# A change to a kernel

A Trainium2 kernel in raw Bass. Each change is traced through the code before it is run; then its result is given, and at the end why.

## The inputs

From the reference program:

~~~python
kernel_name = 'mk_conv_preact_d2_conv_nchw256_8bf67e'
~~~

The reference program's inputs, by name, type and shape:

~~~text
x: float32 [8, 256, 64, 64]
L0_conv_w_off: float32 [27, 256, 3, 3]
L0_conv_b_off: float32 [27]
L0_conv_w_conv: float32 [256, 2304]
L1_conv_g1: float32 [1, 256, 1, 1]
L1_conv_mem_kv: float32 [2, 4, 32, 4]
L1_conv_w_qkv: float32 [384, 256]
L1_conv_w_out: float32 [256, 128]
L1_conv_b_out: float32 [256]
L1_conv_g2: float32 [1, 256, 1, 1]
~~~

## The kernel

This version passes the check below. Parts that the changes do not touch are left out, as marked.

~~~python
from collections import namedtuple
from contextlib import ExitStack
import concourse.bass as bass
import numpy as np
from concourse import mybir
NI, C, H, W = 8, 256, 64, 64
HW = H * W
P = 128
NH = C // P
KK = 9
R = 3
QR, QC = 8, 16
# ... lines 13 to 19 left out
NB = H // PR
# ... lines 21 to 25 left out
TAPS = [(0, 1), (2, 3), (4, 5), (6, 7), (8,)]
NF = len(TAPS)
NJ = MB * NT
NS = 3
XR = H + R
PADR = H + 2
SX, SA = 16.0, 16.0
SW = 256.0
HEADS, DH = 4, 32
HID = HEADS * DH
MEM = 4
CH = 512
NC = HW // CH
RC = CH // W
UP = 256
NU = HW // UP
AHEAD = 4
EPS = 1e-5
XW = (RC + 2) * W
Plan = namedtuple("Plan", "stats gap at space")
INLINE, ALONE = Plan(17, 5, 60, 16), Plan(0, 1, 14, 7)
LAST_STEP = 14
def tables():
    p = np.arange(P)
    t = {}
    t["ident16"] = np.eye(P, dtype=np.float16)
    t["ident32"] = np.eye(P, dtype=np.float32)
    t["ones32"] = np.ones((P, P), np.float32)
    per = C // 32
    t["group_mean"] = ((p[:, None] // per == p[None] // per) / per).astype(np.float32)
    t["head_mask"] = (p[:, None] // DH == p[None] // DH).astype(np.float32)
    sel = np.zeros((P, 2, P), np.float32)
    for j in range(4):
        for k in range(KK):
            for e in range(NE):
                sel[32 * j + k, 0, k * NE + e] = 1
                sel[32 * j + 2 * KK + k, 1, k * NE + e] = 1
            sel[32 * j + KK + k, 0, 64 + k] = 1
            sel[32 * j + k, 0, 96 + k] = 1
    t["spread"] = sel
    sy = np.zeros((P, KK, PR, P), np.float16)
# ... lines 67 to 93 left out
TABLES = ["ident16", "ident32", "ones32", "group_mean", "head_mask", "spread", "pick_y", "pick_x",
# ... lines 95 to 106 left out
def deform_attention(nc, ctx, ni, dram, out):
# ... lines 108 to 119 left out
    wt = sb("wt", [P, KK * NH, 2, C], f16)
    wofft = sb("wofft", [P, KK * NH, 2, 32], f16)
    wqkvt = sb("wqkvt", [P, NH, 3 * HID], f32)
    woutt = sb("woutt", [P, C], f32)
    ident16 = sb("ident16", [P, P], f16)
    ident32 = sb("ident32", [P, P], f32)
# ... lines 126 to 146 left out
    bout = sb("bout", [P, C], f32)
# ... lines 148 to 155 left out
    c1 = sb("c1", [P, 7, NB], f32)
    c2 = sb("c2", [P, 8, 16], f32)
    work = sb("work", [P, 29696], f32)
    def carve(at, n, dt):
        m = n if dt == f32 else n // 2
        v = work[:, at:at + m]
        return v if dt == f32 else v.bitcast(dt)
    xt = carve(0, 2 * NT * 512, f16).rearrange("p (u t c) -> p u t c", u=2, t=NT)
    A_AT = (3072, 9472)
    a_hl = [[carve(A_AT[n] + 1152 * s, KK * MP, f16).rearrange("p (k n) -> p k n", k=KK) for s in range(2)]
            for n in range(2)]
    off_hl = [carve(5376 + CH // 2 * n, CH, f16) for n in range(2)]
    offs = carve(17408, HW, f32)
    t_abs = carve(11776, 512, f32)
    a_full = carve(12288, 512, f32)
    NSB = NH * MB * KK * RP
    S = [[carve(12800 + 2304 * (2 * n + s), NSB, f16).rearrange("p (h u k n) -> p h u k n", h=NH, u=MB, k=KK)
          for s in range(2)] for n in range(2)]
    xs = [carve(22016 + NH * XW * n, NH * XW, f32).rearrange("p (h n) -> p h n", h=NH) for n in range(2)]
    xp = [carve(24576 + NH * XW * n, 2 * NH * XW, f16).rearrange("p (s h n) -> p s h n", s=2, h=NH) for n in range(2)]
    stage = [carve(27136 + 512 * n, 1024, f16) for n in range(2)]
    r_hat, r_sig, r_d = (carve(28160 + CH * n, CH, f32) for n in range(3))
    far_py, far_px, far_m, far_hx, far_t, far_a = (carve(9472 + GK * P * n, GK * P, f32) for n in range(6))
    far_hl = [carve(9472 + 6 * GK * P + GK * P // 2 * n, GK * P, f16) for n in range(2)]
    kv = carve(9472, NB * (2 * HID + 1), f32).rearrange("p (t e) -> p t e", e=2 * HID + 1)
    q_soft = carve(17696, HW, f32)
    an = [carve(at, 1024, f32).rearrange("p (h n) -> p h n", h=NH) for at in (21792, 22816)]
# ... lines 183 to 189 stand in the diff
    kred = carve(28576, 128, f32)
    kdiag = carve(28704, 128, f32)
    ctxn = carve(28832, 128, f32)
    ctxt = carve(28960, 128, f32)
    m2 = carve(29088, 256, f32)
    ekm = carve(29344, 8, f32)
    ekmt = carve(29352, 128, f32)
    wc_raw = x[:, :, :].rearrange("p h n -> p (h n)")[:, 0:NH * KK * C].rearrange("p (h n) -> p h n", h=NH)
    wc_hl = [carve(9472 + 2304 * n, 4608, f16).rearrange("p (h n) -> p h n", h=NH) for n in range(2)]
    wo_raw = x[:, :, :].rearrange("p h n -> p (h n)")[:, 4608:4608 + KK * C]
    wo_hl = [carve(14080 + 1152 * n, KK * C, f16) for n in range(2)]
    wq_raw = work[:, 0:3 * C].rearrange("p (a c) -> p a c", a=3)
    wu_raw = work[:, 1024:1024 + NH * HID].rearrange("p (a c) -> p a c", a=NH)
    bank = [ctx.enter_context(nc.psum_tensor(f"bank{n}", [P, 512], f32)) for n in range(8)]
    xtd = nc.dram_tensor("xt_scratch", (ni * XR + R, W, 2 * C), f16, kind="Internal").ap()
    S_ = {}
    def s(name):
        if name not in S_:
            S_[name] = sem(name)
        return S_[name]
# ... lines 210 to 216 stand in the diff
    BANK_F0, BANK_F1 = 6, 7
    BANK_U, BANK_T = (5, 6), 7
    BANK_FAR = (0, 1, 6)
    NWT = KK * NH * 4 // 8
    N_CONST = 22
    NWO = 5
    def stand(eng):
        eng.sem_inc(s(f"stood_{eng.engine.name}"), 1)
    def some_far(eng):
        eng.wait_ge(s("far_flag_ready"), 1)
        stand(eng)
        return eng.value_load(far_flag[0:1, 0:1], min_val=0, max_val=1) > 0
    def chunk_steps(plan, g):
        return [(c, g - plan.at - plan.space * c) for c in range(NC) if 0 <= g - plan.at - plan.space * c <= LAST_STEP]
    def front_end(plan):
        return plan.at + plan.space * (NC - 1) + LAST_STEP
    def statistics_at(plan, g):
# ... lines 234 to 240 left out
    def _(sp):
        for name, tile in (("ident16", ident16), ("ident32", ident32), ("ones32", ones32),
# ... lines 243 to 245 left out
            full = tile[tuple(slice(None) for _ in tile.shape)]
# ... lines 247 to 258 left out
        sp.dma_start(bout[:, :], dram["L1_conv_b_out"].rearrange("(o n) -> o n", o=1).to_broadcast([P, C])
# ... lines 260 to 264 left out
        for n in range(ni + 1):
            sp.dma_start(xtd[XR * n:XR * n + R, :, :].rearrange("r (a w) c -> (r a) (w c)", a=32),
                         vhat[0:R * 32, 0:2 * W * C // 32]).then_inc(s("zero_rows"), 16)
# ... lines 268 to 307 left out
        def front_alone(n, image):
            for g in range(front_end(ALONE) + 1):
                front(n, image, g, ALONE)
            scratch_written(n)
            stand(sp)
        sp.wait_ge(s("prepared"), 1)
        sp.wait_ge(s("zero_rows"), 16 * (ni + 1))
        front_alone(0, 0)
        for u in range(2):
            source_tiles(0, 0, u)
        for c in range(NC):
            load(0, c)
        def output(i, image, c):
            sp.wait_ge(s("y_ready"), i * NU + (c + 1) * (CH // UP) + OPEN)
            if i is not image:
                stand(sp)
            sp.dma_start(out[image].rearrange("h p n -> p h n")[:, :, c * CH:(c + 1) * CH],
                         x[:, :, c * CH:(c + 1) * CH]).then_inc(s(f"y_out{c}"), 16)
        def macros(i):
            last = i == ni - 1
            for g in range(NM * NJ + 1):
# ... lines 329 to 335 stand in the diff
                            load(i, c)
                for u, n in ((1, m), (0, m + 1)):
                    if j == NT * (1 - u) and 1 <= n <= (NM - 1 if last else NM):
                        sp.wait_ge(s("sampled"), (i * NM + n) * NJ + (u + 1) * NT)
                        if n == NM:
                            scratch_written(i + 1)
                        source_tiles(i + n // NM, n % NM, u)
                if not last:
                    n = i + 1
                    front(n, n, g, INLINE)
        for i in range(ni):
            macros(i)
        for c in range(NC):
            output(ni - 1, ni - 1, c)
        with sp.If(some_far(sp)):
            with sp.Fori(0, ni) as k:
                i = sp.snap(k + ni, min_val=ni, max_val=2 * ni)
# ... lines 353 to 369 left out
    def _(pool):
# ... lines 371 to 373 left out
        for name in OPENED2:
# ... lines 375 to 402 left out
    def gn_sums(layer, d, n):
# ... lines 404 to 410 left out
        d.inc(nc.vector.tensor_tensor(g[:, 1, :], mv[layer][:, :, 0], mv[layer][:, :, 0], ALU.mult))
        d.wait()
        nc.vector.tensor_tensor(g[:, 1, :], g[:, 1, :], mv[layer][:, :, 1], ALU.add).then_inc(s(f"gn_sums{layer}"), 1)
    def gn_variance(layer, d, n, means):
# ... lines 415 to 418 left out
        d.inc(nc.vector.tensor_tensor(g[:, 4, :], g[:, 2, :], g[:, 2, :], ALU.mult))
# ... lines 420 to 423 left out
    def gn_scale(layer, d, n):
# ... lines 425 to 428 left out
        d.inc(nc.vector.tensor_tensor(g[:, 7, :], g[:, 6, :], g[:, 6, :], ALU.mult))
        d.wait()
        d.inc(nc.vector.tensor_tensor(g[:, 7, :], g[:, 7, :], g[:, 4, :], ALU.mult))
        d.wait()
        d.inc(nc.vector.tensor_scalar(g[:, 7, :], g[:, 7, :], -0.5, 1.5, ALU.mult, ALU.add))
        d.wait()
        sc = SX if layer == 0 else 1.0
        d.inc(nc.vector.scalar_tensor_tensor(g[:, 9, :], g[:, 6, :], sc, g[:, 7, :], ALU.mult, ALU.mult))
        d.wait()
        d.inc(nc.vector.scalar_tensor_tensor(g[:, 10, :], g[:, 2, :], -1.0, g[:, 9, :], ALU.mult, ALU.mult))
# ... lines 439 to 441 left out
    def _(dve):
        d = Count(dve, s("dve_prep"))
        def scale_of(n, rows, raw, back):
# ... lines 445 to 452 left out
            d.inc(nc.vector.tensor_scalar(wall[:, n, 3:4], wall[:, n, 1:2], back, None, ALU.mult))
            d.wait()
            d.inc(nc.vector.tensor_scalar(wall[:, n, 2:3], wall[:, n, 2:3], SW, None, ALU.mult))
            d.wait()
        dve.wait_ge(s("wc_in"), 16)
        scale_of(0, slice(0, P), wc_raw, 1.0 / (SW * SX * SA))
        d.inc(nc.vector.tensor_scalar(wc_raw, wc_raw, wall[:, 0, 2:3], None, ALU.mult))
# ... lines 460 to 464 left out
        scale_of(1, slice(0, P), wo_raw, 1.0 / (SW * SX))
# ... lines 466 to 468 left out
        d.inc(nc.vector.tensor_scalar(wo_raw, wo_raw, wall[:, 1, 2:3], None, ALU.mult))
# ... lines 470 to 483 left out
        for a in range(3):
            for h in range(NH):
                n = a * NH + h
                dve.wait_ge(s("wa_ready"), n + 1)
                nc.vector.tensor_scalar(wqkvt[:, h, a * P:(a + 1) * P], bank[2 + n % 2][:, 0:P], g1[:, h:h + 1],
                                        float(C) ** 0.5, ALU.mult, ALU.mult).then_inc(s("wa_copied"), 1)
# ... lines 490 to 501 left out
        d.inc(nc.vector.tensor_scalar(bias_r[:, 1:2], bias_r[:, 1:2], 0.5, None, ALU.mult))
        d.inc(nc.vector.tensor_scalar(boff_half[:, :], boff_all[:, :], 0.5, None, ALU.mult))
# ... lines 504 to 508 left out
        ocn = Count(dve, s("dve_oc"))
# ... lines 510 to 514 left out
        def inside(c):
            return slice(W if c == 0 else 0, XW - W if c == NC - 1 else XW)
        def normalize(n, c):
            dve.wait_ge(s(f"xs_in{c % 2}"), (n * NC + (NC + c) // 2 + 1) * 16)
            for h in range(NH):
                v = xs[c % 2][:, h, inside(c)]
                nc.vector.tensor_scalar(v, v, gst[0][:, 9, h:h + 1], gst[0][:, 10, h:h + 1], ALU.mult,
                                        ALU.add).then_inc(s("xn_ready"), 1)
        def low_part(n, c, h):
            dve.wait_ge(s("xn_hi"), (n * NC + c) * NH + h + 1)
            hi, lo = (xp[c % 2][:, part, h, inside(c)] for part in range(2))
            if h == 0 and c in (0, NC - 1):
                edge = slice(0, W) if c == 0 else slice(XW - W, XW)
# ... lines 528 to 534 left out
        def offset_step(n, c, k):
            cols = slice(c * CH, (c + 1) * CH)
            if k == 10:
# ... lines 538 to 542 left out
                nc.vector.tensor_scalar(r_d[64:105, :], r_d[64:105, :], -8.0, SX, ALU.max, ALU.mult).then_inc(s("r_read"), 1)
# ... lines 544 to 550 left out
            if k == 12:
# ... lines 552 to 556 left out
                rd.inc(nc.vector.scalar_tensor_tensor(r_hat[0:63, :], r_sig[0:63, :], 1.0, r_hat[0:63, :], ALU.add,
                                                      ALU.mult))
# ... lines 559 to 567 left out
        def front(n, g, plan):
# ... lines 569 to 578 left out
            for c, k in chunk_steps(plan, g):
# ... lines 580 to 585 left out
                if k == 8 and isinstance(n, int):
                    dve.wait_ge(s("off_copied"), n * NC + c + 1)
                    nc.vector.scalar_tensor_tensor(off_hl[1], bank[BANK_F1][:, :], wall[:, 1, 3:4], off_hl[0], ALU.mult,
# ... lines 589 to 597 left out
        def coefficients(q, f):
            n = MP * len(TAPS[f])
            dve.wait_ge(s("a_lo"), q + OPEN)
            dve.wait_ge(s("hx_read"), q + 1 + 2)
            dve.wait_ge(s("hy_ready"), q + 1)
            nc.vector.scalar_tensor_tensor(a_full[:, 0:n], t_abs[:, 0:n], 1.0, bank[BANK_HY][:, 0:n],
                                           ALU.subtract, ALU.mult).then_inc(s("a_full"), 1)
        def coefficients_low(q, par, f):
# ... lines 606 to 608 left out
            nc.vector.scalar_tensor_tensor(lo, a_full[:, 0:n], 0.0, hi, ALU.max, ALU.subtract).then_inc(s("a_lo"), 1)
        def front_alone(n):
            for g in range(front_end(ALONE) + 1):
                front(n, g, ALONE)
# ... lines 613 to 620 left out
        def add_conv(i, m):
            dve.wait_ge(s("conv_done"), i * NM + m + 1 + 2)
            for h in range(NH):
                v = x[:, h, ds(m * MP, MP)]
                ins = nc.vector.scalar_tensor_tensor(v, bank[BANK_O][:, h * MP:(h + 1) * MP], wall[:, 0, 3:4], v,
                                                     ALU.mult, ALU.add)
            ins.then_inc(s("x1_ready"), 1)
            dve.wait_ge(s("x1_ready"), i * NM + m + 1 + OPEN)
            for h in range(NH):
                ins = nc.vector.bn_stats(st[1][:, h, ds(m, 1), :], x[:, h, ds(m * MP, MP)])
            ins.then_inc(s("st1_ready"), 1)
        O_STEPS = 2
        def output_step(i, n):
            if n < NU:
                at = i * NU + n
                cs = slice(2 * (n % 8), 2 * (n % 8) + 2)
                ocn.at(at * O_STEPS)
                dve.wait_ge(s("o_sqrt"), at + 1 + 2)
                ocn.inc(nc.vector.tensor_scalar(c1[:, 4, cs], c1[:, 3, cs], 1e-12 / float(C) ** 0.5, None, ALU.max))
# ... lines 640 to 653 stand in the diff
                    ins = nc.vector.scalar_tensor_tensor(v, bank[BANK_T][:, h * UP:(h + 1) * UP], g2[:, h:h + 1], v,
                                                         ALU.mult, ALU.add)
                ins.then_inc(s("y_ready"), 1)
        def macros(i):
            last = i == ni - 1
            if i > 0:
                for n in range(AHEAD):
                    output_step(i - 1, n)
            for g in range(NM * NJ):
                m, j = divmod(g, NJ)
                f, par = j // 2, m % 2
                if f < NF and (m + 1 < NM or not last):
                    if j % 2 == 0:
                        coefficients(group_of(i, m + 1) + f, f)
# ... lines 668 to 674 stand in the diff
                if i == ni - 2 and g == front_end(INLINE) + 1:
                    farthest()
                if i == ni - 2 and g == front_end(INLINE) + 4:
                    flag()
                if m >= 1 and j == NJ - 1:
                    if m % 2 == 1:
                        dve.wait_ge(s(f"x_in{m // 2}"), (i + 1) * 16)
                    add_conv(i, m - 1)
            add_conv(i, NM - 1)
        def far_image(i, far):
            def far_group(m, n, o):
                g = o // MB
                dve.wait_ge(s("far_spread"), n + 1)
                for k in range(GK):
                    cols = slice(k * P, (k + 1) * P)
                    for b, dst, ch in ((0, far_py, g * GK + k), (1, far_px, KK + g * GK + k)):
                        ins = nc.vector.scalar_tensor_tensor(dst[:, cols], bank[BANK_FAR[b]][:, cols], boff_all[:, ch:ch + 1],
# ... lines 692 to 694 left out
                nc.vector.scalar_tensor_tensor(far_hx, far_m, 1.0, far_hx, ALU.add, ALU.mult).then_inc(s("far_hx_ready"), 1)
                dve.wait_ge(s("far_hx_ready"), n + 1)
                stand(dve)
                with dve.Fori(0, NB) as q:
# ... lines 699 to 701 left out
                    nc.vector.tensor_tensor(far_a, far_t, far_hx, ALU.mult).then_inc(s("far_a"), 1)
# ... lines 703 to 724 left out
        def layer1(i):
# ... lines 726 to 731 left out
            def normalized(n):
                if n >= 2:
                    dve.wait_ge(s("qkv_tile"), i * NB + 4 * (n - 1))
                for h in range(NH):
                    ins = nc.vector.tensor_scalar(an[n % 2][:, h, :], x[:, h, n * CH:(n + 1) * CH], gst[1][:, 9, h:h + 1],
                                                  gst[1][:, 10, h:h + 1], ALU.mult, ALU.add)
                ins.then_inc(s("an_ready"), 1)
            def summed(n):
                u = n % 2
                dve.wait_ge(s(f"sq_ready{u}"), i * (NC // 2) + n // 2 + 1 + OPEN)
                nc.vector.tensor_tensor(sq[u][:, 0, :], sq[u][:, 0, :], sq[u][:, 1, :], ALU.add).then_inc(s("sq_added"), 1)
            OD_STEPS = 1 + NC + 2
            def inverse_norm(n):
                cs = slice(4 * n, 4 * n + 4)
                od.at(i * OD_STEPS + 1 + n)
                dve.wait_ge(s("norm_sqrt"), i * NC + n + 1)
                od.inc(nc.vector.tensor_scalar(c1[:, 1, cs], c1[:, 0, cs], 1e-12, None, ALU.max))
                od.wait()
                nc.vector.reciprocal(c1[:, 2, cs], c1[:, 1, cs]).then_inc(s("rnorm"), 1)
# ... lines 751 to 780 left out
            def softened(n):
# ... lines 782 to 791 left out
                nc.vector.tensor_tensor(query(n), query(n), wide(rs), ALU.mult).then_inc(s("q_ready"), 1)
# ... lines 793 to 803 left out
            kd.inc(nc.vector.tensor_scalar(c2[:, 6, 3:4], c2[:, 6, 2:3], -1.0, None, ALU.mult))
            kd.wait()
            nc.vector.tensor_scalar(kdiag, ident32[:, :], c2[:, 6, 2:3], None, ALU.mult).then_inc(s("kdiag_ready"), 1)
# ... lines 807 to 820 left out
            dve.wait_ge(s("ctx_ready"), i + 1)
            od.at(i * OD_STEPS + 1 + NC)
            od.inc(nc.vector.reciprocal(c2[:, 6, 4:5], bank[7][:, HID:HID + 1]))
            od.wait()
            od.inc(nc.vector.tensor_scalar(ctxn, bank[7][:, 0:HID], c2[:, 6, 4:5], float(DH) ** -0.5, ALU.mult, ALU.mult))
            od.wait()
            nc.vector.tensor_tensor(ctxn, ctxn, head_mask[:, :], ALU.mult).then_inc(s("ctxn_ready"), 1)
            dve.wait_ge(s("ctx_t"), i + 1)
            nc.vector.tensor_copy(ctxt, bank[6][:, 0:P]).then_inc(s("ctxt_ready"), 1)
            dve.wait_ge(s("m2_psum"), i + 1)
            nc.vector.scalar_tensor_tensor(m2, bout[:, :], 1.0 / HEADS, bank[6][:, 0:C], ALU.mult,
                                           ALU.add).then_inc(s("m2_ready"), 1)
        dve.wait_ge(s("zero_rows"), 16 * (ni + 1))
        front_alone(0)
        for f in range(NF):
            coefficients(f, f)
            coefficients_low(f, 0, f)
# ... lines 838 to 844 stand in the diff
                i = dve.snap(k + ni, min_val=ni, max_val=2 * ni)
# ... lines 846 to 852 stand in the diff
        act.wait_ge(s("prepared"), 1)
        act.wait_ge(s("const_in"), 16 * N_CONST)
        ra = Count(act, s("act_r"))
        def high_part(n, c):
            act.wait_ge(s("off_ready"), n * NC + c - 2 + 1 + 2)
            v = slice(W if c == 0 else 0, XW - W if c == NC - 1 else XW)
            for h in range(NH):
                act.wait_ge(s("xn_ready"), (n * NC + c) * NH + h + 1)
                nc.scalar.activation(xp[c % 2][:, 0, h, v], xs[c % 2][:, h, v], ACT.Copy).then_inc(s("xn_hi"), 1)
        def front(n, g, plan):
            if g == plan.at - 3:
                act.wait_ge(s("gn_var0"), n + 1)
                nc.scalar.activation(gst[0][:, 5, :], gst[0][:, 4, :], ACT.Sqrt).then_inc(s("gn_sqrt0"), 1)
            for c, k in chunk_steps(plan, g):
                at = n * NC + c
                if k == 1:
                    high_part(n, c)
                if k == 5:
                    act.wait_ge(s("xt_ready0"), at + 1)
                    act.wait_ge(s("xt_out0"), at * 16 + OPEN)
                    nc.scalar.activation(stage[0], bank[BANK_F0][:, :].bitcast(f16), ACT.Copy).then_inc(s("xt_copied0"), 1)
                if k == 7:
                    act.wait_ge(s("off_ready"), at + 1 + 2)
                    nc.scalar.activation(off_hl[0] if isinstance(n, int) else offs[:, c * CH:(c + 1) * CH],
                                         bank[BANK_F1][:, :], ACT.Copy, scale=wall[:, 1, 3:4]).then_inc(s("off_copied"), 1)
                if k == 10:
# ... lines 879 to 881 left out
                    ra.inc(nc.scalar.activation(r_sig[0:63, :], bank[BANK_F1][0:63, :], ACT.Tanh, bias=bias_r[0:63, 1:2],
                                                scale=0.5))
                    ra.inc(nc.scalar.activation(r_hat[0:63, :], bank[BANK_F0][0:63, :], ACT.Abs, bias=bias_r[0:63, 0:1]))
                if k == 11:
                    ra.at(at * 2 + 2)
                    ra.wait()
                    nc.scalar.activation(r_hat[0:63, :], r_hat[0:63, :], ACT.Relu, bias=SA / 2,
                                         scale=-SA / 2).then_inc(s("r_act"), 1)
        def distance(q, f):
            n = MP * len(TAPS[f])
            act.wait_ge(s("hx_ready"), q + 1)
            act.wait_ge(s("a_full"), q - 1 + 1 + 2)
            nc.scalar.activation(t_abs[:, 0:n], bank[BANK_HX][:, 0:n], ACT.Abs, bias=small[:, 0:1],
                                 scale=1.0 / SX).then_inc(s("hx_read"), 1)
        def coefficients_high(q, par, f):
            act.wait_ge(s("a_full"), q + 1 + 2)
            hi = a_hl[par][0][:, TAPS[f][0]:TAPS[f][-1] + 1, :].rearrange("p k n -> p (k n)")
            nc.scalar.activation(hi, a_full[:, 0:MP * len(TAPS[f])], ACT.Relu).then_inc(s("a_hi"), 1)
        def front_alone(n):
            for g in range(front_end(ALONE) + 1):
                front(n, g, ALONE)
        def sampled_high(tau, par, j):
            u, t = j // NT, j % NT
            a, e = COLS[t]
            act.wait_ge(s("sampled"), tau + 1 + NJ)
            src = bank[BANK_S[j % NS]][:, 0:NH * KK * PR * (e - a)].rearrange("p (h k n) -> p h k n", h=NH, n=e - a)
# ... lines 908 to 926 stand in the diff
                for n in range(AHEAD):
                    output_unit(i - 1, n)
            for g in range(NM * NJ):
                m, j = divmod(g, NJ)
                f, par = j // 2, m % 2
                if j == 0:
                    act.wait_ge(s("conv_done"), i * NM + m - 1 + 2)
                if f < NF and (m + 1 < NM or not last):
                    if j % 2 == 0:
                        distance(group_of(i, m + 1) + f, f)
# ... lines 937 to 943 stand in the diff
        def far_image(i, far):
            def far_group(m, n, o):
                g = o // MB
                act.wait_ge(s("far_spread"), n + 1)
                for k in range(GK):
                    cols = slice(k * P, (k + 1) * P)
                    ch = 2 * KK + g * GK + k
                    nc.scalar.activation(far_m[:, cols], bank[BANK_FAR[2]][:, cols], ACT.Tanh, bias=boff_half[:, ch:ch + 1], scale=0.5)
                act.wait_ge(s("far_coords"), n + 1)
                nc.scalar.activation(far_px, far_px, ACT.Abs).then_inc(s("far_px_abs"), 1)
                act.wait_ge(s("far_px_abs"), n + 1)
                nc.scalar.activation(far_hx, far_px, ACT.Relu, bias=SA / 2, scale=-SA / 2).then_inc(s("far_hat"), 1)
                with act.Fori(0, NB) as q:
                    t = n * NB + q
                    act.wait_ge(s("far_a"), t + OPEN)
                    nc.scalar.activation(far_t, far_py, ACT.Abs, bias=far_rows[:, ds(MB * m + o % MB + NB - 1 - q, 1)]
                                         ).then_inc(s("far_py_abs"), 1)
                    act.wait_ge(s("far_py_abs"), t + 1)
                    nc.scalar.activation(far_t, far_t, ACT.Relu, bias=1.0, scale=-1.0).then_inc(s("far_hy"), 1)
            def far_high(n, o):
                u, g = o % MB, o // MB
                act.wait_ge(s("far_sampled"), n + 1)
                for h in range(NH):
                    src = bank[BANK_S[h]][:, 0:GK * P].rearrange("p (k n) -> p k n", k=GK)
                    ins = nc.scalar.activation(S[0][0][:, h, u, g * GK:(g + 1) * GK, :], src, ACT.Copy)
                ins.then_inc(s("far_s_hi"), 1)
            def far_macro(m):
                for o in range(NO):
                    far_group(m, (far * NM + m) * NO + o, o)
                    if o == 0:
                        act.wait_ge(s("conv_done"), i * NM + m + 2)
# ... lines 975 to 977 left out
        def layer1(i):
# ... lines 979 to 981 left out
            nc.scalar.activation(gst[1][:, 5, :], gst[1][:, 4, :], ACT.Sqrt).then_inc(s("gn_sqrt1"), 1)
            act.wait_ge(s("dve_gn1"), (i + 1) * GN_STEPS)
            def squares(n):
                u = n % 2
                act.wait_ge(s(f"sq_used{u}"), i * (NC // 2) + n // 2 + OPEN)
                for h in range(NH):
                    ins = nc.scalar.activation(sq[u][:, h, :], x[:, h, n * CH:(n + 1) * CH], ACT.Square,
                                               bias=gst[1][:, 10, h:h + 1], scale=gst[1][:, 9, h:h + 1])
                ins.then_inc(s(f"sq_ready{u}"), 1)
            def root(n):
                act.wait_ge(s(f"sq_used{n % 2}"), i * (NC // 2) + n // 2 + 1 + OPEN)
                nc.scalar.activation(c1[:, 0, 4 * n:4 * n + 4], bank[6 + n % 2][:, 0:4], ACT.Sqrt).then_inc(s("norm_sqrt"), 1)
# ... lines 994 to 996 left out
            for n in range(NC):
# ... lines 998 to 1000 left out
                for t in range(4):
                    ti = 4 * n + t
                    act.wait_ge(s("qkv_tile"), i * NB + ti + 1)
                    nc.scalar.activation(q_soft[:, ti * HID:(ti + 1) * HID], bank[t][:, 0:HID], ACT.Copy,
                                         scale=c1[:, 2, ti:ti + 1])
                    nc.scalar.activation(kv[:, ti, 0:2 * HID], bank[t][:, HID:3 * HID], ACT.Copy,
                                         scale=c1[:, 2, ti:ti + 1]).then_inc(s("tile_copied"), 1)
# ... lines 1008 to 1014 left out
                q_exponential(n)
            act.wait_ge(s("kdiag_ready"), i + 1)
            nc.scalar.activation(ekm[:, 0:MEM], memk[:, :], ACT.Exp, bias=c2[:, 6, 3:4]).then_inc(s("ekm_ready"), 1)
            for n in range(NC):
                u = n % 2
                act.wait_ge(s("k_shifted"), i * NC + n + 1)
                act.wait_ge(s(f"ctx_done{u}"), i * (NC // 2) + n // 2 + OPEN)
                nc.scalar.activation(ek[u], ekx[u], ACT.Exp).then_inc(s(f"ek_ready{u}"), 1)
                if n + 3 < NC:
                    q_exponential(n + 3)
                act.wait_ge(s("q_t"), i * NC + n + 1)
                nc.scalar.activation(q_soft[:, n * CH:(n + 1) * CH], bank[4 + n % 2][:, :],
                                     ACT.Copy).then_inc(s("q_t_copied"), 1)
        front_alone(0)
        for f in range(NF):
            distance(f, f)
            coefficients_high(f, 0, f)
# ... lines 1032 to 1038 stand in the diff
                i = act.snap(k + ni, min_val=ni, max_val=2 * ni)
# ... lines 1040 to 1046 stand in the diff
        mm = nc.tensor.matmul
        pe.wait_ge(s("const_in"), 16 * N_CONST)
        pe.wait_ge(s("wc_split"), 1)
        for e in range(NWT):
            if e >= 2:
                pe.wait_ge(s("wt_copied"), e - 1)
            b = bank[e % 2][:, :].bitcast(f16)
            for n in range(8):
                k, half, part, oh = (2 * e + n // 4) // NH, (2 * e + n // 4) % NH, n // 2 % 2, n % 2
                c0 = k * C + half * P
                ins = nc.tensor.transpose(b[:, n * P:(n + 1) * P], wc_hl[part][:, oh, c0:c0 + P], ident16[:, :])
            ins.then_inc(s("wt_ready"), 1)
        pe.wait_ge(s("wo_split"), 1)
        for e in range(NWO):
            pe.wait_ge(s("wt_copied"), NWT + e - 1)
            b = bank[(NWT + e) % 2][:, :].bitcast(f16)
            for n in range(min(8, 2 * KK * NH - 8 * e)):
                kh, part = (8 * e + n) // 2, n % 2
                tap, half = kh // NH, kh % NH
                c0 = tap * C + half * P
# ... lines 1067 to 1069 left out
        for n in range(9):
# ... lines 1071 to 1078 left out
            nc.tensor.transpose(bank[2 + n % 2][0:src.shape[1], 0:P], src, ident32[:, :]).then_inc(s("wa_ready"), 1)
        pe.wait_ge(s("wa_copied"), 8)
        mm(bank[3][:, 0:1], spread[0:27, 0, :], boff[:, :], start=True, stop=True)
        mm(bank[3][:, 1:2], spread[0:27, 1, :], boff[:, :], start=True, stop=True).then_inc(s("bias_rows"), 1)
# ... lines 1083 to 1096 left out
        def offsets(n, c, r0, r1):
            for r in range(r0, r1):
                for a, b in PASSES:
                    for j in range(4):
                        e = 4 * r + j
                        if e < KK * NH:
# ... lines 1103 to 1107 left out
                            ins = mm(dst[:, :, a0:a1], wofft[:, e, a, :], src[:, :, a0 + dx:a1 + dx],
                                     start=e < 4 and (a, b) == (0, 0), stop=e + 4 >= KK * NH and (a, b) == PASSES[-1],
                                     skip_group_check=True)
            if r1 == -(-KK * NH // 4):
                ins.then_inc(s("off_ready"), 1)
        def spread_out(n, c):
# ... lines 1114 to 1117 left out
            for e, b in enumerate((BANK_F0, BANK_F1)):
                if isinstance(n, int):
                    for part in range(2):
                        ins = mm(bank[b][:, :], spread16[:, e, :], off_hl[part], start=part == 0, stop=part == 1)
                else:
                    ins = mm(bank[b][:, :], spread[:, e, :], offs[:, c * CH:(c + 1) * CH], start=True, stop=True)
            ins.then_inc(s("r_ready"), 1)
        def front(n, g, plan):
            if g == plan.at - 5:
                pe.wait_ge(s("gn_sums0"), n + 1)
                mm(bank[BANK_F1][:, 0:4], group_mean[:, :], gst[0][:, 0:2, :].rearrange("p a h -> p (a h)"), start=True,
# ... lines 1129 to 1139 left out
        def coefficients(q, m, f):
            pe.wait_ge(s("hx_read"), q + 2)
            for e, k in enumerate(TAPS[f]):
                ins = mm(bank[BANK_HX][:, e * MP:(e + 1) * MP], pick_x[:, k, :], dxw[:, m * MP:(m + 1) * MP],
                         start=True, stop=True)
            ins.then_inc(s("hx_ready"), 1)
            pe.wait_ge(s("a_full"), q + 2)
            for e, k in enumerate(TAPS[f]):
                dst = bank[BANK_HY][:, e * MP:(e + 1) * MP].rearrange("p (u y x) -> p u y x", u=MB, y=PR)
                src = vhat[:, m * MP:(m + 1) * MP].rearrange("p (u y x) -> p u y x", u=MB, y=PR)
                for y in range(PR):
                    ins = mm(dst[:, :, y, :], pick_y[:, k, y, :], src[:, :, y, :], start=True, stop=True,
                             skip_group_check=True)
            ins.then_inc(s("hy_ready"), 1)
        def front_alone(n):
            for g in range(front_end(ALONE) + 1):
                front(n, g, ALONE)
        CONV = [(oh, k, half, a, b) for oh in range(NH) for k in range(KK) for half in range(NH) for a, b in PASSES]
        def conv(par, c0, c1):
            for c in range(c0, c1):
                oh, k, half, a, b = CONV[c]
                ins = mm(bank[BANK_O][:, oh * MP:(oh + 1) * MP].rearrange("p (u n) -> p u n", u=MB),
                         wt[:, k * NH + half, a, oh * P:(oh + 1) * P], S[par][b][:, half, :, k, :], start=c == 0,
                         stop=c % (len(CONV) // NH) == len(CONV) // NH - 1, skip_group_check=True)
            if c1 == len(CONV):
                ins.then_inc(s("conv_done"), 1)
        def output_step(i, n):
# ... lines 1167 to 1186 stand in the diff
            def sample(tau, m, j):
                u, t = j // NT, j % NT
                a0, a1 = COLS[t]
                n = KK * PR * (a1 - a0)
                if j == 0:
                    pe.wait_ge(s("a_lo"), group_of(i, m) + NF + OPEN)
                if t == 0:
                    pe.wait_ge(s(f"xt_in{u}"), (tiles_of(i, m) + 1) * (16 * NT))
                pe.wait_ge(s("s_lo"), tau + 1 - NS + NS)
                for h in range(NH):
                    dst = bank[BANK_S[j % NS]][:, h * n:(h + 1) * n].rearrange("p (k y x) -> p k y x", k=KK, y=PR)
                    for a, b in PASSES:
                        src = a_hl[m % 2][b][:, :, u * RP:(u + 1) * RP].rearrange("p k (y x) -> p k y x", y=PR)[:, :, :, a0:a1]
                        ins = mm(dst, xt[:, u, t, a * C + h * P:a * C + (h + 1) * P], src,
                                 start=h == 0 and (a, b) == (0, 0), stop=(a, b) == PASSES[-1], skip_group_check=True)
                ins.then_inc(s("sampled"), 1)
            def macro(m):
                cut = [0, 0] + [10 * n for n in range(1, 10)] + [99, 108]
                for j in range(NJ):
                    f, g = j // 2, m * NJ + j
                    if j % 2 == 0 and f < NF and (m + 1 < NM or not last):
                        if m + 1 == NM and j == 0:
# ... lines 1209 to 1219 stand in the diff
                        conv((m - 1) % 2, cut[j], cut[j + 1])
                    if not last:
                        if g == 2 * NJ:
                            pe.wait_ge(s("y_ready"), i * NU + OPEN)
                        front(i + 1, g, INLINE)
            if i > 0:
                for n in range(AHEAD):
                    output_step(i - 1, n)
            for m in range(NM):
                macro(m)
            pe.wait_ge(s("s_lo"), (i + 1) * (NM * NJ) + NS)
            pe.wait_ge(s("x1_ready"), i * NM + NM - 1 + OPEN)
            conv((NM - 1) % 2, 0, len(CONV))
        def far_image(i, far):
            def far_group(m, n, o):
                u, g = o % MB, o // MB
                for k in range(GK):
                    for b in range(3):
                        ch = b * KK + g * GK + k
                        ins = mm(bank[BANK_FAR[b]][:, k * P:(k + 1) * P], of_channel[:, ch:ch + 1].to_broadcast([P, P]),
# ... lines 1240 to 1244 left out
                for h in range(NH):
                    mm(dst[h], zero16[:, :], some, start=True, stop=False, skip_group_check=True)
                with pe.Fori(0, NB) as q:
# ... lines 1248 to 1250 left out
                    for h in range(NH):
                        for a, b in PASSES:
                            ins = mm(dst[h], xt[:, 0, 0, a * C + h * P:a * C + (h + 1) * P], far_hl[b], start=False,
                                     stop=False, skip_group_check=True)
                    ins.then_inc(s("far_used"), 1)
                for h in range(NH):
                    ins = mm(dst[h], zero16[:, :], some, start=False, stop=True, skip_group_check=True)
# ... lines 1258 to 1269 left out
        def layer1(i):
            pe.wait_ge(s("gn_sums1"), i + 1)
            mm(bank[0][:, 0:4], group_mean[:, :], gst[1][:, 0:2, :].rearrange("p a h -> p (a h)"), start=True,
               stop=True).then_inc(s("gn_means1"), 1)
            def sums(n):
# ... lines 1275 to 1277 left out
                for t in range(4):
                    ins = mm(bank[6 + n % 2][:, t:t + 1], sq[n % 2][:, 0, t * P:(t + 1) * P], ones32[:, 0:1], start=True,
# ... lines 1280 to 1282 left out
            for n in range(NC):
                pe.wait_ge(s("an_ready"), i * NC + n + 1)
                for t in range(4):
                    if n >= 1:
                        pe.wait_ge(s("tile_copied"), i * NB + 4 * (n - 1) + t + 1)
                    for h in range(NH):
                        ins = mm(bank[t][:, 0:3 * HID], an[n % 2][:, h, t * P:(t + 1) * P], wqkvt[:, h, :],
# ... lines 1290 to 1293 left out
            def q_transposes(n):
# ... lines 1295 to 1297 left out
                for t in range(4):
                    ins = nc.tensor.transpose(bank[4 + n % 2][:, t * P:(t + 1) * P],
                                              q_soft[:, n * CH + t * P:n * CH + (t + 1) * P], ident32[:, :])
                ins.then_inc(s("q_t"), 1)
            def context(n):
                u = n % 2
                pe.wait_ge(s(f"ek_ready{u}"), i * (NC // 2) + n // 2 + 1 + OPEN)
                for t in range(4):
                    ins = mm(bank[7][:, 0:HID + 1], ek[u][:, t * P:(t + 1) * P], kv[:, 4 * n + t, HID:2 * HID + 1],
# ... lines 1307 to 1309 left out
            nc.tensor.transpose(bank[6][:, 0:P], kred, ident32[:, :]).then_inc(s("kred_t"), 1)
            q_transposes(0)
            pe.wait_ge(s("kdiag_ready"), i + 1)
            mm(bank[6][:, 0:P], ones32[:, :], kdiag, start=True, stop=True).then_inc(s("kmb_ready"), 1)
            pe.wait_ge(s("ekm_ready"), i + 1)
            pe.wait_ge(s("kmb_copied"), i + 1)
            nc.tensor.transpose(bank[6][0:MEM, 0:P], ekm[:, 0:MEM], ident32[:, :]).then_inc(s("ekm_t"), 1)
# ... lines 1317 to 1319 left out
                context(n)
                if n + 2 < NC:
                    q_transposes(n + 2)
            pe.wait_ge(s("ekmt_ready"), i + 1)
            mm(bank[7][:, 0:HID + 1], ekmt[0:MEM, :], memv[:, :], start=False, stop=True,
               skip_group_check=True).then_inc(s("ctx_ready"), 1)
            pe.wait_ge(s("ctxn_ready"), i + 1)
            nc.tensor.transpose(bank[6][:, 0:P], ctxn, ident32[:, :]).then_inc(s("ctx_t"), 1)
            pe.wait_ge(s("ctxt_ready"), i + 1)
            mm(bank[6][:, 0:C], ctxt, woutt[:, :], start=True, stop=True).then_inc(s("m2_psum"), 1)
            pe.wait_ge(s("m2_ready"), i + 1)
            pe.wait_ge(s("q_t_copied"), (i + 1) * NC)
            pe.wait_ge(s("tile_copied"), (i + 1) * NB)
        front_alone(0)
        pe.wait_ge(s("r_done"), 1 + OPEN)
        for f in range(NF):
            coefficients(f, 0, f)
# ... lines 1337 to 1343 stand in the diff
                i = pe.snap(k + ni, min_val=ni, max_val=2 * ni)
# ... lines 1345 to 1351 stand in the diff
def build_program(nc, shapes, ni):
    dram = {}
    for name, (shape, dt) in shapes.items():
        dram[name] = nc.dram_tensor(f"in_{name}_dram", shape, dt, kind="ExternalInput").ap()
    dram["x_v"] = dram["x"].rearrange("n (h p) r w -> n h p (r w)", p=P)
    y = nc.dram_tensor("out_0_dram", (ni, C, H, W), mybir.dt.float32, kind="ExternalOutput").ap()
    with ExitStack() as ctx:
        deform_attention(nc, ctx, ni, dram, y.rearrange("n (h p) r w -> n h p (r w)", p=P))
def kernel(**inputs):
    import concourse.bacc as _bacc
    from concourse import mybir as _mybir
    from concourse.bass_utils import run_bass_kernel_spmd as _run
    nc = _bacc.Bacc("TRN2", target_bir_lowering=False, num_devices=1)
    arrays, shapes = {}, {}
    for name, a in [(n, inputs[n]) for n in _INS] + list(tables().items()):
        a = np.ascontiguousarray(a)
        arrays[f"in_{name}_dram"] = a
# ... lines 1369 to 1373 left out
~~~

## The check

Each version is built for the chip and then run in the instruction-level simulator with its race detector on. The run must end, and the outputs must be finite and agree with the reference within bounds. A version can fail by a data race, a semaphore race, a deadlock, NaN or inf, wrong values, a read of memory that it has not written, or a refusal by the build. The simulator fills memory that was never written with NaN and refuses most reads of bytes that still belong to an earlier tile. The race detector takes semaphore waits and drains, with what follows from them, as order. Queue order serves between TensorE's matmuls and transposes, except in the row-tile case below; on another engine it does not order a compute instruction's write after an earlier compute instruction's read, whatever the distance. It also counts as data races, when nothing orders them, two engines on one PSUM bank and 32-partition quadrant, reads included; two matmuls from different row tiles of one tiling mode into one bank and quadrant; and two Pool instructions in which different Q7 cores both read or both write the same 16 partitions, the cores being counted from each operand's start partition. A wait on an engine's compute instruction covers its earlier compute instructions. Most reads of SBUF or PSUM bytes last written under another tensor's name are refused, padding included.

## Change 1, to the kernel above

~~~diff
--- before.py
+++ after.py
@@ -183,7 +183,6 @@
     sq = [carve(23840 + 1024 * n, 1024, f32).rearrange("p (h n) -> p h n", h=NH) for n in range(2)]
     ek = [carve(25888 + 512 * n, 512, f32) for n in range(2)]
     ekx = [carve(26912 + 512 * n, 512, f32) for n in range(2)]
-    odiag = [carve(26912 + UP * n, UP, f32) for n in range(2)]
     ow = [carve(21792 + 512 * n, 512, f32) for n in range(3)]
     kmx = carve(27936, 512, f32)
     kmb = carve(28448, 128, f32)
@@ -210,7 +209,7 @@
     OPEN = 1
     OPENED = ["xt_out0", "xt_out1", "far_used", "y_ready", "r_done", "r_act", "r_read", "sq_ready0", "sq_ready1",
               "ek_ready0", "ek_ready1", "x1_ready", "far_a", "a_lo", "sq_used0", "sq_used1", "ctx_done0", "ctx_done1", "far_s_lo"]
-    OPENED2 = ["hx_read", "a_full", "conv_done", "off_ready", "o_sqrt", "o_copied"]
+    OPENED2 = ["hx_read", "a_full", "o_scaled", "conv_done", "off_ready", "o_sqrt", "o_copied"]
     OPENED_NS = ["s_lo"]
     block = ctx.enter_context(nc.Block())
     BANK_HX, BANK_HY, BANK_S, BANK_O = 0, 1, (2, 3, 4), 5
@@ -329,7 +328,7 @@
                 m, j = divmod(g, NJ)
                 if i > 0:
                     for c in range(NC):
-                        if g == max(0, 2 * c + 3 - AHEAD):
+                        if g == max(0, 2 * c + 4 - AHEAD):
                             output(i - 1, i - 1, c)
                         if g == max(5, 2 * NJ * c - 8):
                             sp.wait_ge(s(f"y_out{c}"), i * 16)
@@ -640,14 +639,12 @@
                 ocn.wait()
                 ocn.inc(nc.vector.reciprocal(c1[:, 5, cs], c1[:, 4, cs]))
                 ocn.wait()
-                if n >= 2:
-                    dve.wait_ge(s("o_turned"), at - 1)
-                for t in range(2):
-                    ins = nc.vector.tensor_scalar(odiag[n % 2][:, t * P:(t + 1) * P], ident32[:, :],
-                                                  c1[:, 5, cs.start + t:cs.start + t + 1], None, ALU.mult)
-                ins.then_inc(s("odiag_ready"), 1)
-            if n >= 1:
-                m, at = n - 1, i * NU + n - 1
+                if n >= 3:
+                    dve.wait_ge(s("o_turned"), at - 2)
+                nc.vector.tensor_scalar(ow[n % 3][:, C:2 * C], bank[BANK_U[n % 2]][:, C:2 * C], c1[:, 5, cs.start + 1:cs.start + 2],
+                                        None, ALU.mult).then_inc(s("o_scaled"), 1)
+            if n >= 2:
+                m, at = n - 2, i * NU + n - 2
                 dve.wait_ge(s("o_turned"), at + 1)
                 for h in range(NH):
                     v = x[:, h, m * UP:(m + 1) * UP]
@@ -668,7 +665,7 @@
                     else:
                         coefficients_low(group_of(i, m + 1) + f, 1 - par, f)
                 sampled_low(i * (NM * NJ) + g, par, j)
-                if i > 0 and AHEAD + g <= NU:
+                if i > 0 and AHEAD + g <= NU + 1:
                     output_step(i - 1, AHEAD + g)
                 if not last:
                     front(i + 1, g, INLINE)
@@ -838,7 +835,7 @@
         for i in range(ni):
             macros(i)
             layer1(i)
-        for n in range(NU + 1):
+        for n in range(NU + 2):
             output_step(ni - 1, n)
         with dve.If(some_far(dve)):
             with dve.Fori(0, ni) as k:
@@ -846,7 +843,7 @@
                 front_alone(i)
                 far_image(i, k)
                 layer1(i)
-                for n in range(NU + 1):
+                for n in range(NU + 2):
                     output_step(i, n)
     @block.scalar
     def _(act):
@@ -908,19 +905,25 @@
             hi = S[par][0][:, :, u, :, :].rearrange("p h k (y x) -> p h (k y) x", y=PR)[:, :, :, a:e]
             nc.scalar.activation(hi, src, ACT.Copy).then_inc(s("s_hi"), 1)
         def output_unit(i, n):
-            at = i * NU + n
-            cs = slice(2 * (n % 8), 2 * (n % 8) + 2)
-            act.wait_ge(s("o_psum"), at + 1)
-            act.wait_ge(s("o_sqrt"), at - 2 + 1 + 2)
-            for t in range(2):
-                ins = nc.scalar.activation(sq[n % 2][:, t, 0:C], bank[BANK_U[n % 2]][:, t * C:(t + 1) * C], ACT.Square,
-                                           accum_out=c1[:, 6, cs.start + t:cs.start + t + 1])
-            ins.then_inc(s("o_squared"), 1)
-            act.wait_ge(s("o_squared"), at + 1)
-            nc.scalar.activation(c1[:, 3, cs], c1[:, 6, cs], ACT.Sqrt, scale=1.0 / C).then_inc(s("o_sqrt"), 1)
-            if n >= 3:
-                act.wait_ge(s("o_turned"), at - 2)
-            nc.scalar.activation(ow[n % 3], bank[BANK_U[n % 2]][:, :], ACT.Copy).then_inc(s("o_copied"), 1)
+            if n >= 1:
+                m, at = n - 1, i * NU + n - 1
+                at5 = 2 * (m % 8)
+                act.wait_ge(s("dve_oc"), (at + 1) * 2)
+                if m >= 3:
+                    act.wait_ge(s("o_turned"), at - 2)
+                nc.scalar.activation(ow[m % 3][:, 0:C], bank[BANK_U[m % 2]][:, 0:C], ACT.Copy,
+                                     scale=c1[:, 5, at5:at5 + 1]).then_inc(s("o_copied"), 1)
+            if n < NU:
+                at = i * NU + n
+                cs = slice(2 * (n % 8), 2 * (n % 8) + 2)
+                act.wait_ge(s("o_psum"), at + 1)
+                act.wait_ge(s("o_sqrt"), at - 2 + 1 + 2)
+                for t in range(2):
+                    ins = nc.scalar.activation(sq[n % 2][:, t, 0:C], bank[BANK_U[n % 2]][:, t * C:(t + 1) * C], ACT.Square,
+                                               accum_out=c1[:, 6, cs.start + t:cs.start + t + 1])
+                ins.then_inc(s("o_squared"), 1)
+                act.wait_ge(s("o_squared"), at + 1)
+                nc.scalar.activation(c1[:, 3, cs], c1[:, 6, cs], ACT.Sqrt, scale=1.0 / C).then_inc(s("o_sqrt"), 1)
         def macros(i):
             last = i == ni - 1
             if i > 0:
@@ -937,7 +940,7 @@
                     else:
                         coefficients_high(group_of(i, m + 1) + f, 1 - par, f)
                 sampled_high(i * (NM * NJ) + g, par, j)
-                if i > 0 and AHEAD + g < NU:
+                if i > 0 and AHEAD + g <= NU:
                     output_unit(i - 1, AHEAD + g)
                 if not last:
                     front(i + 1, g, INLINE)
@@ -1032,7 +1035,7 @@
         for i in range(ni):
             macros(i)
             layer1(i)
-        for n in range(NU):
+        for n in range(NU + 1):
             output_unit(ni - 1, n)
         with act.If(some_far(act)):
             with act.Fori(0, ni) as k:
@@ -1040,7 +1043,7 @@
                 front_alone(i)
                 far_image(i, k)
                 layer1(i)
-                for n in range(NU):
+                for n in range(NU + 1):
                     output_unit(i, n)
     @block.tensor
     def _(pe):
@@ -1167,20 +1170,20 @@
             if n < NU:
                 at = i * NU + n
                 pe.wait_ge(s("o_copied"), at - 2 + 1 + 2)
+                pe.wait_ge(s("o_scaled"), at - 2 + 1 + 2)
                 for t in range(2):
                     ins = mm(bank[BANK_U[n % 2]][:, t * C:(t + 1) * C], q_soft[:, n * UP + t * P:n * UP + (t + 1) * P], m2,
                              start=True, stop=True)
                 ins.then_inc(s("o_psum"), 1)
-            if n >= 1:
-                m, at = n - 1, i * NU + n - 1
+            if n >= 2:
+                m, at = n - 2, i * NU + n - 2
                 pe.wait_ge(s("o_copied"), at + 1 + 2)
-                pe.wait_ge(s("odiag_ready"), at + 1)
+                pe.wait_ge(s("o_scaled"), at + 1 + 2)
                 pe.wait_ge(s("y_ready"), at + OPEN)
                 for h in range(NH):
                     for t in range(2):
-                        ins = mm(bank[BANK_T][:, h * UP + t * P:h * UP + (t + 1) * P],
-                                 ow[m % 3][:, t * C + h * P:t * C + (h + 1) * P], odiag[m % 2][:, t * P:(t + 1) * P],
-                                 start=True, stop=True)
+                        ins = nc.tensor.transpose(bank[BANK_T][:, h * UP + t * P:h * UP + (t + 1) * P],
+                                                  ow[m % 3][:, t * C + h * P:t * C + (h + 1) * P], ident32[:, :])
                 ins.then_inc(s("o_turned"), 1)
         def macros(i):
             last = i == ni - 1
@@ -1209,11 +1212,12 @@
                             pe.wait_ge(s("r_done"), (i + 1) * NC + 1 + OPEN)
                         coefficients(group_of(i, m + 1) + f, (m + 1) % NM, f)
                     sample(i * (NM * NJ) + g, m, j)
-                    if i > 0 and AHEAD + g <= NU:
+                    if i > 0 and AHEAD + g <= NU + 1:
                         output_step(i - 1, AHEAD + g)
                     if m >= 1:
                         if g == NJ + 1 and i > 0:
                             pe.wait_ge(s("o_copied"), i * NU + 2)
+                            pe.wait_ge(s("o_scaled"), i * NU + 2)
                         if j == 1:
                             pe.wait_ge(s("s_lo"), i * (NM * NJ) + (m * NJ + NS))
                             pe.wait_ge(s("x1_ready"), i * NM + m - 1 + OPEN)
@@ -1337,7 +1341,7 @@
         for i in range(ni):
             macros(i)
             layer1(i)
-        for n in range(NU + 1):
+        for n in range(NU + 2):
             output_step(ni - 1, n)
         with pe.If(some_far(pe)):
             with pe.Fori(0, ni) as k:
@@ -1345,7 +1349,7 @@
                 front_alone(i)
                 far_image(i, k)
                 layer1(i)
-                for n in range(NU + 1):
+                for n in range(NU + 2):
                     output_step(i, n)
 _INS = ["x", "L0_conv_w_off", "L0_conv_b_off", "L0_conv_w_conv", "L1_conv_g1", "L1_conv_mem_kv", "L1_conv_w_qkv",
         "L1_conv_w_out", "L1_conv_b_out", "L1_conv_g2"]
~~~

### Trace

1. The hunks, in order.
 - Carves: `odiag` (offset 26912) goes. `ow` at 21792 (three slots of 512 fp32) stays.
 - `OPENED2` gains `o_scaled`.
 - SP: `output` moves from `2 * c + 3 - AHEAD` to `2 * c + 4 - AHEAD`.
 - DVE `output_step`: the two `odiag` writes become one scale of `bank[BANK_U[n % 2]][:, C:2 * C]` into `ow[n % 3][:, C:2 * C]`, with `o_scaled`. The residual add lags by two units.
 - DVE loop limits: `NU + 1` in macros, and range `NU + 2` in the tails.
 - ACT `output_unit`: a scaled copy of unit n-1's first half, then squares and root of unit n. Its loop limits grow by one.
 - PE `output_step`: `o_scaled` waits added, lag two, matmul against `odiag` becomes `transpose` against `ident32`. The macro wait at `g == NJ + 1` gains `o_scaled`, and the loop limits grow.

2. Carves. HW = 4096 and UP = 256, so NU = 16. `ow` ends at 21792 + 1536 = 23328, below `sq` at 23840. No printed line after the change names `odiag`. Both halves of an `ow` slot are written before the transpose: ACT writes 0:C and DVE writes C:2C, and PE waits on `o_copied` and `o_scaled`. Closed.

3. Semaphore offset. The `OPENED2` names are compared with an extra 2 throughout: `pe.wait_ge(s("o_copied"), at - 2 + 1 + 2)` is met for at = 0 and 1 by the opening 2. `o_scaled` is compared in the same form. The loop `for name in OPENED2` has its body left out, but the new name sits in the same list. Closed on the printed lines.

4. Is there a cycle among PE, ACT and DVE? Take unit 0.
 - PE step 0 raises `o_psum`. ACT unit 0 squares and raises `o_sqrt`. DVE step 0 waits `o_sqrt` >= 3, computes max and reciprocal (`dve_oc` 2), then scales (`o_scaled` 3).
 - PE step 1 fills bank 6. ACT unit 1 waits `dve_oc` >= 2, copies unit 0 (`o_copied` 3), then squares unit 1.
 - PE step 2 waits `o_copied` >= 3 and `o_scaled` >= 3, refills bank 5, then turns unit 0. DVE step 2 scales unit 2, then adds unit 0 after `o_turned` >= 1.
 - At unit 3, DVE waits `o_turned` >= 1, which PE step 2 gave. ACT's copy of unit 3, in unit 4, waits the same.
 - Last: PE step 17 turns unit 15, ACT unit 16 copies unit 15, DVE step 17 adds it. No cycle appears.

5. Loop ends in macros. `cut` has 13 entries, so NJ = 12. AHEAD + g <= 17 gives g up to 13 on PE and DVE. AHEAD + g <= 16 gives g up to 12 on ACT. All 16 units are covered. At g = 13 PE runs step 17, then waits `o_copied` and `o_scaled` >= i*16 + 2 before the convolution takes bank 5 (BANK_O). Both readers of the last unit in bank 5 are covered.

6. SP. Chunk c needs units 2c and 2c+1. Unit 2c+1 is added at DVE step 2c+3, which is g = 2c-1, and the issue point is g = 2c. For c = 0 it is g = 0, before the `y_out0` wait at g = 5. For c = 7 it is g = 14. Closed.

7. Operands. The transpose takes an fp32 [128,128] slice and `ident32` into an fp32 bank; `layer1` uses the same form. DVE's scale has one PSUM input and an SBUF per-partition scalar, and writes SBUF. The PSUM page allows this for VectorE. No objection found.

8. Who shares a PSUM bank? Unit m's product lies in one bank, 512 fp32 wide: tile t = 0 in columns 0:256 and t = 1 in 256:512, all 128 partitions. It now has two reading engines. ACT reads `bank[BANK_U[m % 2]][:, 0:C]` for its Copy. DVE reads `bank[BANK_U[n % 2]][:, C:2 * C]` for its scale. Both happen after the reciprocal. Question: does anything put one before the other?

9. DVE side, unit 0. Before the scale, DVE has waited `o_sqrt` >= 3, its own `ocn.wait()`, and for n >= 3 `o_turned`. `o_sqrt` 3 comes from ACT's root of unit 0, which covers ACT's squares but precedes ACT's Copy. DVE waits on no `o_copied`. `o_turned` >= at - 2 speaks only of unit n-3. Hence the Copy is not ordered before the scale.

10. ACT side, unit 0. The Copy stands at the head of `output_unit(i, 1)`, behind `act.wait_ge(s("dve_oc"), (at + 1) * 2)`, which is 2. That count is reached by the reciprocal, the instruction just before the scale. The scale raises `o_scaled`, on which ACT never waits. `o_turned` is asked only for m >= 3 and speaks of unit m-3. Hence the scale is not ordered before the Copy either.

11. Could another path order them? PE's step 2 waits on both, but that comes after both reads. In the run-up (`for n in range(AHEAD)`) and in the tail after `layer1`, ACT calls consecutive units with nothing between, so no sampling wait intervenes. With unit 0 in bank 5, the Copy becomes ready on the same event that lets DVE issue the scale. The same holds for unit 1 in bank 6 and, in the tail, for unit 15.

12. Does the column split save it? The Trainium skill's PSUM page says collisions go by bank and 32-partition quadrant, and that ScalarE-read with VectorE-read on disjoint columns of a bank raises the error. The check also counts reads of one bank by two engines. Before the change only ACT read the U banks in these steps; DVE built `odiag` from SBUF.

13. Other pairs. ACT's squares of unit n precede DVE's scale of unit n through `o_sqrt`. ACT's squares of unit n+1 use the other bank. PE's refill at n+2 waits on both readers. PE's turn into bank 7 waits `y_ready` >= at + 1, so DVE's earlier reads have ended. These close.

14. Weighing. Deadlock, slots, SP timing and operand rules close, and the arithmetic (scale, then turn) is the same product. What remains is the unordered pair of ACT Copy and DVE scale on one U bank, for each unit, first met in the output of the first image. The missing order does not depend on the schedule. The forecast is a data race, in the form of a PSUM bank conflict.

Verdict before the run: it fails with a data race (chance of passing: 4 in 100).

### Result

The version failed with a data race.

~~~text
PsumBankConflict: PSUM bank conflict (core 0): Activation READ(bank5) and the earlier DVE READ(bank5) both use PSUM bank 5, partitions 0-31, and nothing orders them: the earlier instruction is DVE instruction #891 and engine Activation is only synchronized with DVE instructions through #890.
Prior Instruction I-5057 : DVE TensorScalarPtr wait:S[dve_oc]>=2 out=[dt.float32@work_set+22048:[[29696, 128], [1, 256]]] in=[dt.float32@bank5_set+256:[[512, 128], [1, 256]], dt.float32@c1_set+161:[[224, 128], [1, 1]]] op0=AluOpType.mult reverse0=False op1=AluOpType.bypass reverse1=False apply_transpose=False is_tensor_scalar_addr=False is_scalar_tensor_tensor=False is_tensor_tensor_scan=False negate_second_output=False  update:S[o_scaled]++1
Current Instruction I-19129 : ACT Activation wait:S[dve_oc]>=2 out=[dt.float32@work_set+21792:[[29696, 128], [1, 256]]] in=[dt.float32@bank5_set:[[512, 128], [1, 256]], 0, dt.float32@c1_set+160:[[224, 128], [1, 1]], 0] func=ActivationFunctionType.Copy  update:S[o_copied]++1
~~~

## Trying a fix

Steps 8 to 11 found this. The current instruction is ACT's Copy on bank5, the earlier one DVE's scale, #891; ACT is synchronized only through #890, the reciprocal. The Copy must wait for its unit's `o_scaled`; DVE waiting on `o_copied` would close a cycle through `dve_oc`.

~~~diff
--- before.py
+++ after.py
@@ -909,5 +909,5 @@
                 m, at = n - 1, i * NU + n - 1
                 at5 = 2 * (m % 8)
-                act.wait_ge(s("dve_oc"), (at + 1) * 2)
+                act.wait_ge(s("o_scaled"), at + 1 + 2)
                 if m >= 3:
                     act.wait_ge(s("o_turned"), at - 2)
~~~

DVE's scale of unit m precedes ACT's Copy of it, for both banks and in run-up, macros and tails. It also covers the reciprocal that the Copy reads. The scale needs only `o_sqrt` of unit m, raised before this wait, and the turn of unit m-3, so no cycle arises; the next scale needs a later root, so the count is safe. The opening 2 of `o_scaled` rests on a left-out loop, and a fault hidden behind the first is the main risk. Chance of passing: 88 in 100.

The patched version failed with a data race.

~~~text
RaceCondition: Single-core race (core 0)
WRITE(work) without proper synchronization with prior op READ(work) which is PE instruction #5023, but this WRITE is only synchronized with PE instructions through #4998. The current op is SDMA packets on HWDGE queue of SP (qSPDynamicHW) engines 0,1,2,3,4,5,6,7,8,9,10,11,12,13,14,15 (#331 on engine 0).
Prior Instruction I-34843 :  PE Matmult out=[dt.float32@bank7_set+256:[[512, 128], [1, 128]]] in=[dt.float32@ident32_set:[[128, 128], [1, 128]], dt.float32@work_set+21920:[[29696, 128], [1, 128]]] start_tensor_calc=True stop_tensor_calc=True is_transpose=True tile_size=(128, 128) tile_position=(0, 0) 
[cut]
~~~

### A second try, on top of the first

The bank conflict is gone, and a second fault that it hid shows; the message is cut. The current op, on SP's queue, writes `work`. PE's #5023 is the earlier read: column 21920 is `ow[0]`, t=0, h=1. With `xs[0]` at 22016, inside that slice, the write is likely the next image's `xs` load. After unit 13's turn, g=12 brings 6 coefficient matmuls, 6 of `sample` and 4 turns; g=13 brings 6 and the third turn: 25, exactly 4998 to 5023. So #5023 turns unit 15, and SP knows only unit 13. The changed `2 * c + 4 - AHEAD` moved the wait for unit 15's `y_ready` from g=13 to 14, behind a load that likely goes at g=13. SP needs that wait before `front` at g=13; the old `2 * c + 3 - AHEAD` supplies it for both `xs` slots.

~~~diff
--- before.py
+++ after.py
@@ -329,5 +329,5 @@
                 if i > 0:
                     for c in range(NC):
-                        if g == max(0, 2 * c + 4 - AHEAD):
+                        if g == max(0, 2 * c + 3 - AHEAD):
                             output(i - 1, i - 1, c)
                         if g == max(5, 2 * NJ * c - 8):
~~~

At g=13 SP waits for unit 15's add, which follows its turn, before `front` can load `xs`. DVE reaches that add at its own g=13, and PE's turn there follows `sample`, whose tiles SP issued earlier; SP blocks only at g=0 and odd g, and `source_tiles` falls on even g. So no cycle appears. The left-out body of SP's `front`, with the load's exact step, is the remaining risk, besides any third hidden fault. Chance of passing: 88 in 100.

The patched version passed the check.

The run confirms both repairs together in the simulator; the patched version was not run on a chip. It cures both faults, giving up the overlap of scale and Copy and the later `output`. The recount assumes left-out `PR` and `PASSES`; the `xs` load's step is a guess. "would close a cycle through `dve_oc`" is false: the reciprocal precedes both. "SP blocks only at g=0 and odd g" is false: `y_out` is awaited at g=16.

## Why change 1 failed

The deciding rule comes from the check: two engines on one PSUM bank and 32-partition quadrant need an order, reads included, and the Trainium skill's PSUM page agrees. Before the change only ACT read the U banks in these steps; DVE built `odiag` from `ident32`.

The second fault is a write after a read. `xs` shares columns of `work` with `ow`, so a DMA into `xs` must be ordered after the last turn that reads those columns. Before the change, unit 15 was turned and added one step earlier, and SP waited for its `y_ready` at g = 13, before `front`. The longer lag moved that turn to g = 13, and the new `output` index moved the wait to g = 14.

On a chip. By the skill page, overlapping ScalarE and VectorE reads of one bank and quadrant, even of disjoint columns, raise `PSUM_COLLISION` and mostly return wrong data. One event releases both reads, so overlap is likely.

The trace in hindsight. Steps 8 to 10 decided the first fault, by asking what orders the two reads and finding that ACT stops at the reciprocal.

The second fault lay outside what the trace weighed. Step 2 compared `ow` with `sq` and not with `xs`, which begins at 22016, inside `ow[0]`. Step 6 checked that `output` follows the adds and precedes the `y_out0` wait. It did not ask what else SP's wait for `y_ready` had protected at g = 13. So the "Closed" of steps 2 and 6 was wrong, and so was step 14 in saying that slots and SP timing close and that only the bank pair remains. The `front` body that would show the load is left out.

Step 3 rested on the left-out body of the `OPENED2` loop and said so. Step 5 took NJ as 12 from `cut`, since MB and NT are left out. The pass of the patched version, which leaves `o_scaled` and its opening as they are, settles for the simulator the doubts about opening counts, deadlock and operands.

To carry over. When part of a PSUM tile's evacuation moves from one engine to another, check that any two reads of one bank and quadrant are ordered: one engine must wait, directly or through others, for the other's read or for a later compute instruction or drain of that other engine. A wait on an earlier instruction that both depend on does not order them, and separate columns do not help. When a stage is delayed or a wait moved, check also which later writes to shared bytes that wait had been holding back.
